# Second expert matmul widened to 512 moving columns over two PSUM banks, with the result evacuated by ScalarE and VectorE together

A Trainium2 kernel in raw Bass, reviewed for correctness before it was run.

## The reference

~~~python
import numpy as np
import jax
import jax.numpy as jnp
def _softmax(x, axis=-1):
    return jax.nn.softmax(x, axis=axis)
def _gelu(x):
    return jax.nn.gelu(x, approximate=True)
def _silu(x):
    return jax.nn.silu(x)
def _sigmoid(x):
    return jax.nn.sigmoid(x)
def _layernorm(x, axis=-1, eps=1e-05):
    m = jnp.mean(x, axis=axis, keepdims=True)
    v = jnp.var(x, axis=axis, keepdims=True)
    return (x - m) / jnp.sqrt(v + eps)
def _scatter_add(tgt, idx, src, axis=0):
    return tgt.at[idx].add(src)
def _segment_sum(src, seg, n):
    return jax.ops.segment_sum(src, seg, n)
kernel_name = 'mk_flamingo_gated_d1_seqx_r4_3bbf6c'
def setup_inputs(seed: int=0):
    np.random.seed(seed)
    _w = jnp.asarray
    def _rec_inputs():
        import jax
        import jax.numpy as jnp
        _rk = jax.random.key(seed)
        x = -0.0002928 + 1 * jax.random.normal(jax.random.fold_in(_rk, 1), (16, 256, 256), jnp.float32)
        _lenS = 256 - jax.random.randint(jax.random.fold_in(_rk, 7), (16,), 0, max(1, 256 // 4) + 1, jnp.int32)
        _lenS2 = 256 - jax.random.randint(jax.random.fold_in(_rk, 8), (16,), 0, max(1, 256 // 4) + 1, jnp.int32)
        _ctx_1024P = jax.random.normal(jax.random.fold_in(_rk, 11), (16, 16, 256), jnp.float32)
        _ctx_1024c = jax.random.dirichlet(jax.random.fold_in(_rk, 511), 0.3 * jnp.ones((16,), jnp.float32), (16, 256))
        _ctx_1024t = jnp.einsum('bsk,bkd->bsd', _ctx_1024c, _ctx_1024P)
        _ctx_1024t = _ctx_1024t * jax.lax.rsqrt(jnp.mean(jnp.square(_ctx_1024t)) + 1e-12) * 0.953939
        ctx_1024 = -1.39393e-06 + 0.999914 * (_ctx_1024t + 0.3 * jax.random.normal(jax.random.fold_in(_rk, 611), (16, 256, 256), jnp.float32))
        _g = jax.random.normal(jax.random.fold_in(_rk, 9001), (2, 1), jnp.float32)
        _g = jnp.sign(_g) * jnp.maximum(jnp.abs(_g), 1.0) + (_g == 0) * 1.0
        g_xattn = _g[0]
        g_ffn = _g[1]
        return (x, ctx_1024, g_xattn, g_ffn)
    x, ctx_1024, g_xattn, g_ffn = _rec_inputs()
    def _L0_xattn_setup():
        import math
        import jax, jax.numpy as jnp
        import numpy as np
        EMBED = 256
        HEADS = 16
        HDIM = EMBED // HEADS
        key = jax.random.key(seed)
        ks = jax.random.split(key, 11)
        N, L, E = (2, 512, EMBED)
        s = 1.0 / math.sqrt(E)
        return {'q': jax.random.normal(ks[0], (N, L, E), jnp.float32), 'k': jax.random.normal(ks[1], (N, L, E), jnp.float32), 'v': jax.random.normal(ks[2], (N, L, E), jnp.float32), 'Wq': jax.random.normal(ks[3], (E, E), jnp.float32) * s, 'bq': jnp.zeros((E,), jnp.float32), 'Wk': jax.random.normal(ks[4], (E, E), jnp.float32) * s, 'bk': jnp.zeros((E,), jnp.float32), 'Wv': jax.random.normal(ks[5], (E, E), jnp.float32) * s, 'bv': jnp.zeros((E,), jnp.float32), 'Wo': jax.random.normal(ks[6], (E, E), jnp.float32) * s, 'bo': jnp.zeros((E,), jnp.float32)}
    _L0_xattn_all = _L0_xattn_setup()
    _L0_xattn_in = {k: v for k, v in _L0_xattn_all.items() if k in ('Wq', 'bq', 'Wk', 'bk', 'Wv', 'bv', 'Wo', 'bo')}
    del _L0_xattn_all
    def _L0_ffn_setup():
        import jax, jax.numpy as jnp
        import numpy as np
        D_MODEL = 256
        NUM_EXPERTS = 8
        HIDDEN = 512
        TOP_K = 2
        SHARED_HIDDEN = 512
        BATCH, SEQ = (4, 512)
        key = jax.random.key(seed)
        ks = jax.random.split(key, 8)
        s = 1.0 / np.sqrt(D_MODEL)
        sh = 1.0 / np.sqrt(HIDDEN)
        return {'x': jax.random.normal(ks[0], (BATCH, SEQ, D_MODEL), dtype=jnp.float32), 'w_router': jax.random.normal(ks[1], (D_MODEL, NUM_EXPERTS), dtype=jnp.float32) * s, 'w1': jax.random.normal(ks[2], (NUM_EXPERTS, D_MODEL, HIDDEN), dtype=jnp.float32) * s, 'w3': jax.random.normal(ks[3], (NUM_EXPERTS, D_MODEL, HIDDEN), dtype=jnp.float32) * s, 'w2': jax.random.normal(ks[4], (NUM_EXPERTS, HIDDEN, D_MODEL), dtype=jnp.float32) * sh, 'ws1': jax.random.normal(ks[5], (D_MODEL, SHARED_HIDDEN), dtype=jnp.float32) * s, 'ws3': jax.random.normal(ks[6], (D_MODEL, SHARED_HIDDEN), dtype=jnp.float32) * s, 'ws2': jax.random.normal(ks[7], (SHARED_HIDDEN, D_MODEL), dtype=jnp.float32) * sh}
    _L0_ffn_all = _L0_ffn_setup()
    _L0_ffn_in = {k: v for k, v in _L0_ffn_all.items() if k in ('w_router', 'w1', 'w3', 'w2', 'ws1', 'ws3', 'ws2')}
    del _L0_ffn_all
    return {'x': x, 'ctx_1024': ctx_1024, 'g_xattn': g_xattn, 'g_ffn': g_ffn, 'L0_xattn_Wq': _L0_xattn_in['Wq'], 'L0_xattn_bq': _L0_xattn_in['bq'], 'L0_xattn_Wk': _L0_xattn_in['Wk'], 'L0_xattn_bk': _L0_xattn_in['bk'], 'L0_xattn_Wv': _L0_xattn_in['Wv'], 'L0_xattn_bv': _L0_xattn_in['bv'], 'L0_xattn_Wo': _L0_xattn_in['Wo'], 'L0_xattn_bo': _L0_xattn_in['bo'], 'L0_ffn_w_router': _L0_ffn_in['w_router'], 'L0_ffn_w1': _L0_ffn_in['w1'], 'L0_ffn_w3': _L0_ffn_in['w3'], 'L0_ffn_w2': _L0_ffn_in['w2'], 'L0_ffn_ws1': _L0_ffn_in['ws1'], 'L0_ffn_ws3': _L0_ffn_in['ws3'], 'L0_ffn_ws2': _L0_ffn_in['ws2']}
def reference(x, ctx_1024, g_xattn, g_ffn, L0_xattn_Wq, L0_xattn_bq, L0_xattn_Wk, L0_xattn_bk, L0_xattn_Wv, L0_xattn_bv, L0_xattn_Wo, L0_xattn_bo, L0_ffn_w_router, L0_ffn_w1, L0_ffn_w3, L0_ffn_w2, L0_ffn_ws1, L0_ffn_ws3, L0_ffn_ws2):
    import jax
    import jax.numpy as jnp
    def _L0_xattn_ref(q, k, v, Wq, bq, Wk, bk, Wv, bv, Wo, bo):
        import math
        import jax, jax.numpy as jnp
        import numpy as np
        EMBED = 256
        HEADS = 16
        HDIM = EMBED // HEADS
        N, L, E = q.shape
        h, d = (HEADS, HDIM)
        qh = (q @ Wq.T + bq).reshape(N, L, h, d)
        kh = (k @ Wk.T + bk).reshape(N, L, h, d)
        vh = (v @ Wv.T + bv).reshape(N, L, h, d)
        energy = jnp.einsum('nqhd,nkhd->nhqk', qh, kh)
        attn = jax.nn.softmax(energy / math.sqrt(d), axis=-1)
        out = jnp.einsum('nhql,nlhd->nhqd', attn, vh)
        out = out.transpose(0, 2, 1, 3).reshape(N, L, E)
        return out @ Wo.T + bo
    def _L0_ffn_ref(x, w_router, w1, w3, w2, ws1, ws3, ws2):
        import jax, jax.numpy as jnp
        import numpy as np
        D_MODEL = 256
        NUM_EXPERTS = 8
        HIDDEN = 512
        TOP_K = 2
        SHARED_HIDDEN = 512
        BATCH, SEQ = (4, 512)
        orig_shape = x.shape
        xf = x.reshape(-1, D_MODEL)
        T = xf.shape[0]
        logits = xf @ w_router
        scores = jax.nn.softmax(logits, axis=-1)
        expert_weights, expert_indices = jax.lax.top_k(scores, TOP_K)
        cw = jnp.zeros((T, NUM_EXPERTS), dtype=xf.dtype)
        cw = cw.at[jnp.arange(T)[:, None], expert_indices].add(expert_weights)
        h = jax.nn.silu(jnp.einsum('td,edh->teh', xf, w1)) * jnp.einsum('td,edh->teh', xf, w3)
        y = jnp.einsum('teh,ehd->ted', h, w2)
        moe_out = jnp.einsum('te,ted->td', cw, y)
        shared = jax.nn.silu(xf @ ws1) * (xf @ ws3) @ ws2
        out = shared / (TOP_K + 1) + moe_out * (TOP_K / (TOP_K + 1))
        return out.reshape(orig_shape)
    x = x + jnp.tanh(g_xattn[0]) * _L0_xattn_ref(_layernorm(x, axis=-1), ctx_1024, ctx_1024, L0_xattn_Wq, L0_xattn_bq, L0_xattn_Wk, L0_xattn_bk, L0_xattn_Wv, L0_xattn_bv, L0_xattn_Wo, L0_xattn_bo)
    x = x + jnp.tanh(g_ffn[0]) * _L0_ffn_ref(_layernorm(x, axis=-1), L0_ffn_w_router, L0_ffn_w1, L0_ffn_w3, L0_ffn_w2, L0_ffn_ws1, L0_ffn_ws3, L0_ffn_ws2)
    return x
_drawn_inputs = setup_inputs
def setup_inputs(seed=0):
    import zlib
    import numpy as np
    out = dict(_drawn_inputs(seed))
    spreads = {'L0_xattn_bq': (0.0, 0.39),
     'L0_xattn_bk': (0.0, 0.8),
     'L0_xattn_bv': (0.0, 0.1),
     'L0_xattn_bo': (0.0, 0.1)}
    factors = {}
    for name, (base, spread) in spreads.items():
        noise = np.random.default_rng([zlib.crc32(name.encode()), seed]).standard_normal(out[name].shape)
        drawn = base * np.exp(spread * noise) if base else spread * noise
        out[name] = jnp.asarray(drawn.astype(out[name].dtype))
    for name, factor in factors.items():
        out[name] = (out[name] * factor).astype(out[name].dtype)
    return out
~~~

## The kernel before

This version passed the check below.

Parts that the change does not touch are left out, as marked.

~~~python
from contextlib import ExitStack
import numpy as np
import concourse.bass as bass
from concourse import mybir
F32 = mybir.dt.float32
F32R = mybir.dt.float32r
I32 = mybir.dt.int32
U32 = mybir.dt.uint32
ALU = mybir.AluOpType
ACT = mybir.ActivationFunctionType
AX = mybir.AxisListType.X
P = 128
NB, L, E = 16, 256, 256
H, D = 16, 16
NX, HID = 8, 512
TC = L // P
EC = E // P
FC = HID // P
NTOK = NB * L
R = 3
RV = 4
RX = 7
RC = 2
AHEAD = 4
W_ORDER = (1, 0, 2, 3)
PAIRS = H // 2
HALF = PAIRS // 2
LATE = 2
ROWS = 64
GAP = ROWS // D
MROW = ROWS - 1
WP = 3
X2_PARTS = 4
PVW = 32
TR = 256
TS = TR // P
REG = NTOK + 2 * TR
NT = (2 * NTOK) // TR + 2 * NX
NR = NT + 1
assert NT - (2 * NTOK) // TR == NB
MIX_FROM = 2
EARLY = 6
WALL = (NX,) + tuple(range(NX))
SHARED = 2
SPLIT_AT = NB - 3
LAST_X = NB - AHEAD
BIAS_AT = {LAST_X: (LAST_X - 1, LAST_X), LAST_X + 1: (NB - 3, NB - 2, NB - 1)}
WSZ = 2 * EC * HID + FC * E
W3O, W2O = EC * HID, 2 * EC * HID
NST = NTOK // P
NS = NTOK // TR
XW = E + 1
QD = 32
FQ = E // (P // QD)
C_ID, C_UP, C_ONE, C_MROW = 0, P, 2 * P, 3 * P
C_EB = C_MROW + 1
C_TRI = C_EB + NX
C_THR = C_TRI + NX * NX
NTHR = NTOK // TR + 1
C_TI = C_THR + NTHR
C_MH = C_TI + NR
C_PAD = C_MH + 1
C_T2 = C_PAD + 1
C_T3 = C_T2 + NST
CW = C_T3 + NST
T_ROW, T_B, T_E, T_Z = 0, NR, NR + NX, NR + 2 * NX
T_N, T_L3, T_L1, T_L2 = T_Z + NX, T_Z + NX + 1, T_Z + NX + 2, T_Z + NX + 3
TW = T_L2 + 1
# ... lines 69 to 97 left out
def build(nc, x, ctxT, gates, wT, bqk, bv, bo, wr, wall, cst, out):
    with ExitStack() as keep:
        def sem(name):
            return keep.enter_context(nc.semaphore(name))
        def sb(stack, name, shape, dt=F32):
            return stack.enter_context(nc.sbuf_tensor(name, shape, dt))
        qk_d = nc.dram_tensor("qk_d", (R, 8, P, L), F32, kind="Internal").ap()
        xs_d = nc.dram_tensor("xs_d", (NX * REG, XW), F32, kind="Internal").ap()
        yd = nc.dram_tensor("y_d", (2 * NTOK + P, E), F32, kind="Internal").ap()
        xT_d = nc.dram_tensor("xT_d", (NB, P, EC * L), F32, kind="Internal").ap()
        x2_d = nc.dram_tensor("x2_d", (NB, P, TC * E), F32, kind="Internal").ap()
        K = sb(keep, "consts", [P, CW])
        ident = K[:, C_ID:C_ID + P]
        gt = sb(keep, "gates_sb", [P, 2])
        gate = sb(keep, "gate_tanh", [P, 2])
        gsc = sb(keep, "gate_scaled", [P, 2])
        acc = sb(keep, "mask_total", [P, TC, NX], F32R)
        counters = sb(keep, "counters", [P, 2, P], F32R)
        wraw = sb(keep, "w_raw", [P, WSZ])
        w_h0 = sb(keep, "w_h0", [P, WSZ], F32R)
        w_l0 = sb(keep, "w_l0", [P, WSZ], F32R)
        tab = sb(keep, "table", [1, TW], I32)
        spare_v = sb(keep, "spare_v", [P, 1])
        spare_p = sb(keep, "spare_p", [P, 2])
        zero = sb(keep, "zero_rows", [P, XW])
        wts = sb(keep, "router_wts", [P, NST, 2])
        with ExitStack() as a:
            wt_h = sb(a, "wt_h", [P, 3, EC, E], F32R)
            wt_l = sb(a, "wt_l", [P, 3, EC, E], F32R)
            bqk_s = sb(a, "bqk_s", [P, 4])
# ... lines 128 to 176 left out
        with ExitStack() as m:
            xsT = [sb(m, f"xsT_{i}", [P, EC, TR]) for i in range(2)]
            xg_h = sb(m, "xg_h", [P, EC, TR], F32R)
            xg_l = sb(m, "xg_l", [P, EC, TR], F32R)
            sg = sb(m, "sg", [P, FC, TR])
            gg = sb(m, "gg", [P, FC, TR])
            gT_h = sb(m, "gT_h", [P, FC, TR], F32R)
            gT_l = sb(m, "gT_l", [P, FC, TR], F32R)
            ysh = sb(m, "y_shared", [P, EARLY, TS * E])
            with ExitStack() as w:
                w_h, w_l = [], []
                for i in range(2):
                    w_h.append(sb(w, f"w_h{i + 1}", [P, WSZ], F32R))
                    w_l.append(sb(w, f"w_l{i + 1}", [P, WSZ], F32R))
                w_h.append(w_h0)
                w_l.append(w_l0)
            yg = sb(m, "y_pairs", [P, NB, TS, 2, E])
            x2a = sb(m, "x2_all", [P, NB, TS * E])
            xq = sb(m, "xq", [P, TR // QD, FQ])
            y_s = sb(m, "y_s", [P, TS, E])
            go = sb(m, "go", [P, 2])
            to = sb(m, "y_rows", [P, TS], I32)
            dlt = sb(m, "list_shift", [P, NX])
            o_o = [sb(m, f"oo_{i}", [P, TS, E]) for i in range(2)]
            cnt = sb(m, "cnt", [P, NX])
            tge = sb(m, "tge", [P, NX, NTHR])
            ntl = sb(m, "ntl", [P, NX])
            tend = sb(m, "tend", [P, NX])
            tgt = sb(m, "tgt", [P, NR, NX])
            tpr = sb(m, "tpr", [P, NR, NX])
            tpe = sb(m, "tpe", [P, NX, NX])
            te_n = sb(m, "te_n", [P, NR])
            tb_n = sb(m, "tb_n", [P, NR])
            tabf = sb(m, "tabf", [P, TW])
        fin_h, fin_l = (u[0][:, 0:FC * TR].rearrange("p (f t) -> p f t", f=FC) for u in (w_h, w_l))
        SS = keep.enter_context(nc.psum_tensor("bank_ss", [P, 1024], F32))
        SM = keep.enter_context(nc.psum_tensor("bank_sm", [P, 1024], F32))
        bank = [SS[:, 0:512], SS[:, 512:1024], SM[:, 0:512], SM[:, 512:1024]]
        bank += [keep.enter_context(nc.psum_tensor(f"bank{i}", [P, 512], F32)) for i in range(4, 8)]
        T2, T0, T1 = bank[5], bank[6], bank[7]
        OT = [bank[4][:, 0:L], bank[4][:, L:2 * L]]
        V_RAMP, Q_RAMP = bank[4], T1
        mT_p, lg_p, rk_p = T0[0:H, 0:L], T1[:, 0:TC * NX], T2[:, 0:TC * NX]
        rk_tail = bank[4][:, 0:TC * NX]
        lg_tail = T2[:, TC * NX:2 * TC * NX]
        first_mT = (mT[0:2 * HALF, :], oT_h[0:2 * HALF, 0, :])
        psX, psY, psH1, psH3 = bank[4], bank[5], bank[2:4], bank[0:2]
        k_in = sem("k_in"); wt_in = [sem(f"wt_in{w}") for w in range(4)]; wth_ok = sem("wth_ok"); wtl_ok = sem("wtl_ok"); few_in = sem("few_in"); bqk_in = sem("bqk_in")
        zero_ok = sem("zero_ok"); q_zero = [sem(f"q_zero{i}") for i in range(R)]; k_init = [sem(f"k_init{i}") for i in range(R)]; v_init = sem("v_init"); gate_ok = sem("gate_ok"); count_ok = sem("count_ok"); bo_ps = sem("bo_ps"); gbo_ok = sem("gbo_ok")
# ... lines 226 to 239 left out
        xn2T_ps = sem("xn2T_ps"); xn2T_ok = sem("xn2T_ok"); lg_ps = sem("lg_ps"); lgc_ok = sem("lgc_ok"); pos_ok = sem("pos_ok"); lgd_ok = sem("lgd_ok")
        ex_ok = sem("ex_ok"); oh_ok = sem("oh_ok"); rk_ps = sem("rk_ps"); slot_ok = sem("slot_ok")
        sc_done = [sem(f"sc_done{k}") for k in range(2)]; acc_ok = sem("acc_ok")
        chain = sem("chain")
        cnt_ps = sem("cnt_ps"); tab_ok = sem("tab_ok"); ends_ok = sem("ends_ok"); z_first = sem("z_first"); z_done = sem("z_done");
        w_in = [sem(f"w_in{i}") for i in range(WP)]; w_used = sem("w_used"); w_ok = sem("w_ok")
        xg_in = sem("xg_in"); xs_in = [sem(f"xs_in{i}") for i in range(2)]; xt_ok = sem("xt_ok"); xh_ok = sem("xh_ok"); xl_ok = sem("xl_ok")
        h1_ps = sem("h1_ps"); h3_ps = sem("h3_ps"); sg_ok = sem("sg_ok"); g_ok = sem("g_ok")
        gh_ok = sem("gh_ok"); gl_ok = sem("gl_ok"); w2_ps = sem("w2_ps"); last_up = sem("last_up"); last_sg = sem("last_sg"); last_g = sem("last_g"); last_gh = sem("last_gh"); last_gl = sem("last_gl"); last_w2 = sem("last_w2"); last_mix = sem("last_mix"); last_st = sem("last_st")
        y_ok = sem("y_ok"); y_st = sem("y_st"); to_in = sem("to_in"); go_ok = sem("go_ok"); tok_ok = sem("tok_ok"); x2_in = sem("x2_in")
        yg_in = [sem(f"yg_in{i}") for i in range(NB)]
        spare_ok = sem("spare_ok"); mix_ok = sem("mix_ok"); o_st = [sem(f"o_st{i}") for i in range(2)]
        block = keep.enter_context(nc.Block())
        def iterations(e, one):
            for i in range(-AHEAD, NB):
                one(i)
        def by_scalar(batch):
            return batch.b < NB - 3
        def among_first(batch, n):
            return batch.b < n
        def exp_bank(b, pv):
            return SM if b == NB - 1 and pv % 2 or b == NB - 2 and pv == PAIRS - 1 else SS
        def q_bank(A):
            return Q_RAMP if among_first(A, R) else T2
# ... lines 264 to 269 left out
        def clear_behind(e, lists, done):
            for k in lists:
                z = e.value_load(tab[0:1, T_Z + k:T_Z + k + 1], min_val=0, max_val=NX * REG - 2 * TR)
                e.dma_start(xs_d[bass.ds(z, 2 * TR), :].rearrange("(t p) d -> p t d", p=P),
                            zero[:, :].unsqueeze(1).to_broadcast([P, 2 * TS, XW])).then_inc(done, 16)
        def mixed_at(j):
            first = max(0, 2 * (j - EARLY - MIX_FROM))
# ... lines 277 to 282 left out
        def _(sp):
# ... lines 284 to 423 left out
            def load_rows(u):
                r = tile_row(u)
                moved(sp, y_st, u * 32)
                sp.dma_start(to[:, :].unsqueeze(2), parts(xs_d, r, TR)[:, :, E:XW].bitcast(I32), allow_slow_non_contiguous=True).then_inc(to_in, 16)
            load_routed(2)
            load_shared(EARLY)
# ... lines 430 to 461 left out
            sp.wait_ge(o_st[1], 16 * (NB // 2 - 1))
            sp.wait_ge(last_st, 16 * TS)
        @block.tensor
        def _(pe):
            def three(out, lhs, rhs, n, first=True, last=True):
                r = None
                for k in range(n):
# ... lines 469 to 476 left out
            def half_up(p, ps, off, done):
                for f in range(FC):
                    def weights(k):
                        at = slice(off + k * HID + f * P, off + k * HID + (f + 1) * P)
                        return w_h[p][:, at], w_l[p][:, at]
                    r = three(ps[f // 2][:, f % 2 * TR:(f % 2 + 1) * TR], weights,
                              lambda k: (xg_h[:, k, :], xg_l[:, k, :]), EC)
                r.then_inc(done, 1)
            def up1(g, p):
                pe.wait_ge(xl_ok, g + 1)
                moved(pe, sg_ok, g)
                half_up(p, psH1, 0, h1_ps)
            def up3(g, p):
                moved(pe, g_ok, g)
                half_up(p, psH3, W3O, h3_ps)
            def down(g, p):
                pe.wait_ge(gl_ok, g + 1)
                pe.wait_ge(y_ok, g + 1)
                for t in range(TS):
                    r = three(psY[:, t * E:(t + 1) * E], lambda k: (gT_h[:, k, t * P:(t + 1) * P], gT_l[:, k, t * P:(t + 1) * P]),
                              lambda k: (w_h[p][:, W2O + k * E:W2O + (k + 1) * E],
                                         w_l[p][:, W2O + k * E:W2O + (k + 1) * E]), FC)
                r.then_inc(w2_ps, 1)
            def keep_warm(at, n):
                for k in range(n):
                    pe.matmul(at, wt_h[:, 1, 0, 0:P], wt_h[:, 1, :, :].rearrange("p c n -> p (c n)"), start=True, stop=True)
            def keep_late(n):
                for k in range(n):
                    pe.matmul(T2[:, 0:2 * P], counters[:, 0, :], counters[:, :, :].rearrange("p n q -> p (n q)"), start=True, stop=True)
            def scores_to_exp(V, pv):
                if pv == 0 and V.b == 0:
# ... lines 508 to 556 left out
            def project(bnk, w, oc, src_h, src_l, done):
                three(bnk[:, oc * L:(oc + 1) * L],
                      lambda k: (wt_h[:, w, k, oc * P:(oc + 1) * P], wt_l[:, w, k, oc * P:(oc + 1) * P]),
                      lambda k: (src_h[:, k, :], src_l[:, k, :]), EC).then_inc(done, 1)
            def project_rows(bnk, t, src_h, src_l, high, rest, done):
                three(bnk[:, t * E:(t + 1) * E],
                      lambda k: (src_h[:, k, t * P:(t + 1) * P], src_l[:, k, t * P:(t + 1) * P]),
                      lambda k: (high[:, k, :], rest[:, k, :]), EC).then_inc(done, 1)
            def turn_max(C, S2):
                pe.wait_ge(mx_ok, C.n(PAIRS, PAIRS))
# ... lines 567 to 746 left out
            down(0, SHARED)
            up1(2, SHARED)
            turn_norm(x15)
            up3(2, SHARED)
            logits(x15, lg_p)
            down(1, SHARED)
            rank(x15, rk_tail)
            for g in range(3, EARLY):
                up1(g, SHARED)
                if g == 3:
                    pe.wait_ge(acc_ok, NB)
                    pe.matmul(T0[:, 0:NX], counters[:, 1, :], acc[:, 0, :], start=True, stop=True).then_inc(cnt_ps, 1)
                up3(g, SHARED)
                down(g - 1, SHARED)
            def tile(g, p, before):
                up1(g, p)
                up3(g, p)
                down(g - 1, before)
            def value(column, k, least, most):
                return pe.value_load(tab[0:1, bass.ds(k + column, 1)], min_val=least, max_val=most)
            def expert(k, p, before, tb, ends):
                pe.wait_ge(w_ok, k * WP + 2 * WP)
                tile(tb, p, before)
                te = ends if isinstance(ends, list) else [value(T_E, k + i, EARLY + 2, EARLY + NT) for i in range(ends)]
                with pe.Fori(tb + 1, te[0]) as g:
                    tile(g, p, p)
                return te
            pe.wait_ge(tab_ok, 1)
            expert(0, 0, SHARED, EARLY, 1)
            with pe.Fori(0, (NX - 2) // 2) as kk:
                k = 2 * kk + 1
                ends = expert(k, 1, 0, value(T_B, k, EARLY + 2, EARLY + NT - 2), 2)
                expert(k + 1, 0, 1, ends[0], ends[1:])
            end, = expert(NX - 1, 1, 0, value(T_B, NX - 1, EARLY + 2, EARLY + NT - 2), 1)
            tile(end, SHARED, 1)
            with pe.Fori(end + 1, end + (NB - 1 - EARLY)) as g:
                tile(g, SHARED, SHARED)
            final = end + (NB - 1 - EARLY)
            pe.wait_ge(xl_ok, final + 1)
            pe.wait_ge(sg_ok, final)
            pe.wait_ge(g_ok, final)
            for n in range(2):
                for ps, off in ((psH1, 0), (psH3, W3O)):
                    for f in (2 * n, 2 * n + 1):
                        r = three(ps[n][:, f % 2 * TR:(f % 2 + 1) * TR],
                                  lambda k: (w_h[SHARED][:, off + k * HID + f * P:off + k * HID + (f + 1) * P],
                                             w_l[SHARED][:, off + k * HID + f * P:off + k * HID + (f + 1) * P]),
                                  lambda k: (xg_h[:, k, :], xg_l[:, k, :]), EC)
                r.then_inc(last_up, 1)
# ... lines 796 to 806 left out
        def _(act):
            act.sem_inc(y_ok, 1)
            def high_weights(w):
                act.wait_ge(wt_in[w], 16)
                act.activation(wt_h[:, w, :, :] if w < 3 else wo_h[:, :, :], wt_raw[:, w, :].rearrange("p (c n) -> p c n", c=EC), ACT.Copy).then_inc(wth_ok, 1)
            def high_context(Eb):
                act.wait_ge(c_in, Eb.n(16, 16))
                moved(act, v_ps, Eb.n(2, -2 * (RC - 1)))
                act.activation(c_h[Eb.c_slot][:, :, :], c_s[:, :, :], ACT.Copy).then_inc(ch_ok, 1)
            def clear_k(i):
                act.activation(k4[i][:, :, :], K[:, C_MROW:C_MROW + 1].unsqueeze(2).to_broadcast([P, H // 2, L]), ACT.Copy).then_inc(k_init[i], 1)
            def clear_q(i):
                act.activation(q4[i][:, :, :], zero[:, 0:1].unsqueeze(2).to_broadcast([P, H // 2, L]), ACT.Copy).then_inc(q_zero[i], 1)
            act.wait_ge(zero_ok, 1)
            high_context(Batch(0))
# ... lines 822 to 831 left out
            def head_out(V, g):
                if V:
                    act.wait_ge(pv_ps, V.n(4, g + 1))
                    moved(act, oq_ps, V.n(2, -2))
                    act.activation(oT_s[V.b % 2][:, g, :], OT[g % 2], ACT.Copy).then_inc(ot_ok, 1)
            def from_bank(dst, bnk, ps, b, used, count, done):
                act.wait_ge(ps, b.n(1, 1))
                moved(act, used, count)
                act.activation(dst[:, :, :], bnk[:, :].rearrange("p (c t) -> p c t", c=EC), ACT.Copy).then_inc(done, 1)
            def first_max(half):
                act.wait_ge(mT_ps, half + 1)
                act.activation(first_mT[half], T0[0:2 * HALF, 0:L], ACT.Copy, scale=-1.0).then_inc(mT_ok, 1)
            def out_high(S):
                from_bank(oT_h, T0, oT_ps, S, op_ps, S.n(2), oTh_ok)
# ... lines 846 to 857 left out
            def one(i):
                Eb, A, F, C, S, S2, S3 = (stage(i, k) for k in (4, 3, 2, 0, -1, -2, -3))
                def q_or_k(side, bnk, ps, half):
# ... lines 861 to 872 left out
                    r.then_inc(((qH_ok, qh_ok), (kH_ok, kh_ok))[side][half], 1)
                def before(p):
                    if p == 0 and F:
                        act.wait_ge(v_ps, F.n(2, 2))
                        moved(act, pv_ps, F.n(4, -4 * (RV - 1)))
                        act.activation(v_s[F.v_slot][:, :, :, 0:D], (V_RAMP if among_first(F, R) else T2)[:, :].rearrange("p (t h d) -> p t h d", t=TC, h=H),
                                       ACT.Copy).then_inc(vr_ok, 1)
                    if p == 0 and C and among_first(C, 1):
                        first_max(1)
                    if p == 0 and C and not among_first(C, 1):
                        act.wait_ge(mT_ps, C.n(1, 2))
                        act.wait_ge(first_mrow, 32)
                        moved(act, mrow, C.n(32))
                        act.activation(mT[:, :], mT_p, ACT.Copy, scale=-1.0).then_inc(mT_ok, 1)
                    if p == HALF + 2 and i == -1:
                        first_max(0)
# ... lines 889 to 904 left out
                def behind(p):
# ... lines 906 to 920 left out
                    if i == SPLIT_AT and p in (1, 3, 5):
                        n = p // 2
                        act.wait_ge(w_in[n], 16)
                        act.activation(w_h0[:, part(n)], wraw[:, part(n)], ACT.Copy).then_inc(w_used, 1)
                    if i == NB - 1 and p == 1:
                        x_high_shared(0, 0)
# ... lines 927 to 937 left out
                if A and among_first(A, 1):
                    act.wait_ge(few_in, 64)
                    act.activation(gate[:, :], gt[:, :], ACT.Tanh).then_inc(gate_ok, 1)
                    act.activation(counters[:, :, :].rearrange("p n q -> p (n q)"), K[:, C_UP:C_UP + 2 * P], ACT.Copy).then_inc(count_ok, 1)
            def x_high_shared(j, g):
                act.wait_ge(xs_in[j % 2], 16 * (j // 2) + 16)
                moved(act, h3_ps, g)
                act.activation(xg_h[:, :, :], xsT[j % 2][:, :, :], ACT.Copy).then_inc(xh_ok, 1)
            def x_high_routed(g):
                act.wait_ge(xt_ok, g + 1)
                act.wait_ge(h3_ps, g)
                act.activation(xg_h[:, :, :], psX[:, :].rearrange("p (c t) -> p c t", c=EC), ACT.Copy).then_inc(xh_ok, 1)
            def silu(g):
                act.wait_ge(h1_ps, g + 1)
                moved(act, g_ok, g)
                for n in range(2):
                    r = act.activation(sg[:, 2 * n:2 * n + 2, :].rearrange("p f t -> p (f t)"), psH1[n][:, :], ACT.Silu)
                r.then_inc(sg_ok, 1)
            def g_high(g):
                act.wait_ge(g_ok, g + 1)
                moved(act, w2_ps, g)
                act.activation(gT_h[:, :, :], gg[:, :, :], ACT.Copy).then_inc(gh_ok, 1)
            def y_early(g):
                act.wait_ge(w2_ps, g + 1)
                act.activation(ysh[:, g, :], psY[:, :], ACT.Copy).then_inc(y_ok, 1)
            def y_before(g, sent):
                act.wait_ge(w2_ps, g)
                moved(act, y_st, sent * 32)
                act.activation(y_s[:, :, :].rearrange("p t d -> p (t d)"), psY[:, :], ACT.Copy).then_inc(y_ok, 1)
            iterations(act, one)
            x13, x14, x15 = (Batch(NB - k) for k in (3, 2, 1))
            probs(x15, PAIRS - 2)
            norm_out(x13)
            head_out(x15, 2)
            probs(x15, PAIRS - 1)
            head_out(x15, 3)
            silu(0)
            x_high_shared(1, 1)
# ... lines 976 to 999 left out
            for b in (x13, x14, x15):
                router_exp(b)
            act.wait_ge(tab_ok, 1)
            last = act.value_load(tab[0:1, T_L1:T_L1 + 1], min_val=EARLY + 2 * NX - 1, max_val=EARLY + NT - 1)
            total = act.value_load(tab[0:1, T_N:T_N + 1], min_val=2 * NX, max_val=NT)
            last2 = act.value_load(tab[0:1, T_L2:T_L2 + 1], min_val=2 * NX - 2, max_val=NT - 2)
            end = act.value_load(tab[0:1, T_E + NX - 1:T_E + NX], min_val=EARLY + 2 * NX, max_val=EARLY + NT)
            silu(EARLY + 1)
            x_high_routed(EARLY + 2)
            y_before(EARLY + 1, 0)
            g_high(EARLY + 1)
            with act.Fori(1, last2) as u:
                silu(u + (EARLY + 1))
                x_high_routed(u + (EARLY + 2))
                y_before(u + (EARLY + 1), u)
                g_high(u + (EARLY + 1))
            silu(last)
            x_high_shared(EARLY, end)
            y_before(last, last2)
            g_high(last)
            for j in range(EARLY, NB - 1):
                silu(end + (j - EARLY))
                x_high_shared(j + 1, end + (j + 1 - EARLY))
                if j == EARLY:
                    y_before(end, last2 + 1)
                g_high(end + (j - EARLY))
            act.wait_ge(g_ok, end + (NB - 1 - EARLY))
            for n in range(2):
                act.wait_ge(last_up, n + 1)
                act.activation(sg[:, 2 * n:2 * n + 2, :].rearrange("p f t -> p (f t)"), psH1[n][:, :], ACT.Silu).then_inc(last_sg, 1)
                act.wait_ge(last_g, n + 1)
                act.activation(fin_h[:, 2 * n:2 * n + 2, :], gg[:, 2 * n:2 * n + 2, :], ACT.Copy).then_inc(last_gh, 1)
        @block.vector
        def _(v):
            seen = {"k": 0}
            def mark(ins):
                seen["k"] += 1
                ins.then_inc(chain, 1)
            def settle(apart=False):
                v.wait_ge(chain, seen["k"])
                if apart:
# ... lines 1041 to 1054 left out
            def weights_low(first, count):
                for n, w in list(enumerate(W_ORDER))[first:first + count]:
                    v.wait_ge(wth_ok, n + 1)
                    rest, high = (wt_l[:, w], wt_h[:, w]) if w < 3 else (wo_l[:, :, :], wo_h[:, :, :])
                    v.tensor_tensor(rest, wt_raw[:, w, :].rearrange("p (c n) -> p c n", c=EC), high.bitcast(F32), ALU.subtract).then_inc(wtl_ok, 1)
            def scale_gates():
                v.wait_ge(gate_ok, 1)
# ... lines 1062 to 1072 left out
            clear_v(0)
            def low(dst, ps, high):
                return v.tensor_tensor(dst, ps, high.bitcast(F32), ALU.subtract)
            def stats(src, st):
# ... lines 1077 to 1163 left out
            def one(i):
# ... lines 1165 to 1168 left out
                def variance_ahead():
                    moved(v, xn_ok, Eb.n())
                    mean_and_variance(bst, bmv)
                    add_eps(bmv, var1_ok)
                def before(p):
                    if p == 2 and S3:
                        best_two(S3, lg_p)
# ... lines 1176 to 1183 left out
                def behind(p):
# ... lines 1185 to 1212 left out
                    if i == NB - 1 and p in (0, 1, 3):
                        n = (0, 1, None, 2)[p]
                        v.wait_ge(w_used, n + 1)
                        v.tensor_tensor(w_l0[:, part(n)], wraw[:, part(n)], w_h0[:, part(n)].bitcast(F32), ALU.subtract).then_inc(w_ok, 1)
                    if i == NB - 1 and p == 2:
                        x_low_shared(0, 0)
# ... lines 1219 to 1238 left out
            def x_low_shared(j, g):
                v.wait_ge(xh_ok, g + 1)
                low(xg_l[:, :, :], xsT[j % 2][:, :, :], xg_h[:, :, :]).then_inc(xl_ok, 1)
            def turn_rows(g):
                v.wait_ge(xg_in, g * 64 + 64)
                v.wait_ge(xl_ok, g)
                v.transpose(psX[:, :].rearrange("p (c t q) -> p c t q", c=EC, q=QD),
                            xq[:, :, :].rearrange("p t (c j) -> p c t j", c=EC)).then_inc(xt_ok, 1)
            def x_low_routed(g):
                v.wait_ge(xh_ok, g + 1)
                low(xg_l[:, :, :], psX[:, :].rearrange("p (c t) -> p c t", c=EC), xg_h[:, :, :]).then_inc(xl_ok, 1)
            def gated(g):
                v.wait_ge(sg_ok, g + 1)
                v.wait_ge(h3_ps, g + 1)
                moved(v, gl_ok, g)
                for n in range(2):
                    r = v.tensor_tensor(gg[:, 2 * n:2 * n + 2, :].rearrange("p f t -> p (f t)"),
                                        sg[:, 2 * n:2 * n + 2, :].rearrange("p f t -> p (f t)"), psH3[n][:, :], ALU.mult)
                r.then_inc(g_ok, 1)
            def g_low(g):
                v.wait_ge(gh_ok, g + 1)
                low(gT_l[:, :, :], gg[:, :, :], gT_h[:, :, :]).then_inc(gl_ok, 1)
            iterations(v, one)
            x13, x14, x15 = (Batch(NB - k) for k in (3, 2, 1))
            best_two(x13, lg_tail)
            masks(x13)
            residual(x14)
            residual_stats(x14)
            residual_variance(x14)
            norm(x14)
            positions(x13, rk_tail)
            list_slots(x13)
# ... lines 1271 to 1295 left out
            link(v.tensor_tensor(tabf[:, T_Z:T_Z + NX], cnt[:, :], K[:, C_EB:C_EB + NX], ALU.add))
            v.tensor_copy(tab[0:1, T_Z:T_Z + NX], tabf[0:1, T_Z:T_Z + NX]).then_inc(ends_ok, 1)
            gated(3)
            x_low_shared(4, 4)
# ... lines 1300 to 1325 left out
            v.tensor_copy(tab[0:1, 0:T_Z], tabf[0:1, 0:T_Z])
            v.tensor_copy(tab[0:1, T_N:TW], tabf[0:1, T_N:TW]).then_inc(tab_ok, 1)
            g_low(4)
            v.wait_ge(pos_ok, NB)
            turn_rows(EARLY)
            gated(5)
            x_low_routed(EARLY)
            g_low(5)
            v.wait_ge(tab_ok, 1)
            last = v.value_load(tab[0:1, T_L1:T_L1 + 1], min_val=EARLY + 2 * NX - 1, max_val=EARLY + NT - 1)
            end = v.value_load(tab[0:1, T_E + NX - 1:T_E + NX], min_val=EARLY + 2 * NX, max_val=EARLY + NT)
            turn_rows(EARLY + 1)
            x_low_routed(EARLY + 1)
            gated(EARLY)
            g_low(EARLY)
            for b in (x13, x14, x15):
                score_sum(b)
                score_weights(b)
            with v.Fori(EARLY + 1, last) as g:
                turn_rows(g + 1)
                x_low_routed(g + 1)
                gated(g)
                g_low(g)
            def add_early(j):
                r = v.scalar_tensor_tensor(x2a[:, j, :], ysh[:, j, :], gsc[:, 0:1], x2a[:, j, :], ALU.mult, ALU.add)
                mark(r)
            def add_late(j):
                v.wait_ge(w2_ps, end + (j + 1 - EARLY))
                v.scalar_tensor_tensor(x2a[:, j, :], psY[:, :], gsc[:, 0:1], x2a[:, j, :], ALU.mult, ALU.add).then_inc(y_ok, 1)
            def mix(b):
                v.wait_ge(yg_in[b], 16)
                if b >= EARLY:
                    v.wait_ge(y_ok, end + (b + 2 - EARLY))
                for t in range(TS):
                    r = v.scalar_tensor_tensor(yg[:, b, t, 0, :], yg[:, b, t, 0, :], wts[:, TS * b + t, 0:1],
                                               x2a[:, b, t * E:(t + 1) * E], ALU.mult, ALU.add)
                link(r)
# ... lines 1363 to 1367 left out
            def add_pair(b, k):
                v.wait_ge(yg_in[b], 16)
                settle()
                for t in range(TS):
                    at = x2a[:, b, t * E:(t + 1) * E]
                    r = v.scalar_tensor_tensor(at, yg[:, b, t, k, :], wts[:, TS * b + t, k:k + 1], at, ALU.mult, ALU.add)
                mark(r)
            PAIR_AT = {NB - 5: (NB - 1, 0), NB - 4: (NB - 1, 1), NB - 3: (NB - 2, 0), NB - 2: (NB - 2, 1)}
            x_low_shared(EARLY, end)
            gated(last)
            g_low(last)
            v.wait_ge(x2_in, 16 * X2_PARTS)
            for j in range(EARLY // 2):
                add_early(j)
            for j in range(EARLY, NB):
                if j + 1 < NB:
                    x_low_shared(j + 1, end + (j + 1 - EARLY))
                    gated(end + (j - EARLY))
                    if j in PAIR_AT:
                        add_pair(*PAIR_AT[j])
                    g_low(end + (j - EARLY))
                else:
                    v.wait_ge(gl_ok, end + (j - EARLY))
                    for n in range(2):
                        v.wait_ge(last_up, n + 1)
                        v.wait_ge(last_sg, n + 1)
                        v.tensor_tensor(gg[:, 2 * n:2 * n + 2, :].rearrange("p f t -> p (f t)"),
                                        sg[:, 2 * n:2 * n + 2, :].rearrange("p f t -> p (f t)"), psH3[n][:, :], ALU.mult).then_inc(last_g, 1)
                        v.wait_ge(last_gh, n + 1)
                        low(fin_l[:, 2 * n:2 * n + 2, :], gg[:, 2 * n:2 * n + 2, :], fin_h[:, 2 * n:2 * n + 2, :]).then_inc(last_gl, 1)
# ... lines 1398 to 1407 left out
            settle()
            v.wait_ge(w2_ps, end + (b + 1 - EARLY))
            v.wait_ge(o_st[b % 2], (b // 2) * 16)
            v.scalar_tensor_tensor(o_o[b % 2][:, :, :].rearrange("p t d -> p (t d)"), psY[:, :], gsc[:, 0:1], x2a[:, b, :], ALU.mult, ALU.add).then_inc(mix_ok, 1)
            b = NB - 1
            v.wait_ge(o_st[b % 2], (b // 2) * 16)
# ... lines 1414 to 1418 left out
        def _(po):
# ... lines 1420 to 1422 left out
            def cut(k, p, tiles=None, which=range(WP)):
                for i in which:
                    po.wait_ge(w_in[i], 16 * (k + 1))
                    if tiles is not None and i == 0:
                        po.wait_ge(w2_ps, tiles)
                    po.tensor_copy(w_h[p][:, part(i)], wraw[:, part(i)]).then_inc(w_used, 1)
                    po.wait_ge(w_used, k * WP + i + 1)
                    for half in range(2):
# ... lines 1431 to 1449 left out
            def scatter(S3, k):
# ... lines 1451 to 1455 left out
                own = (C_T2, C_T3)[k] + S3.n(TC)
                po.tensor_copy(xn2_s[S3.slot][:, :, E].bitcast(I32), K[:, own:own + TC]).then_inc(tok_ok, 1)
                po.wait_ge(tok_ok, S3.n(2, k + 1))
                carry(S3.n(2, k))
                for t in range(TC):
# ... lines 1461 to 1463 left out
            def one(i):
                Eb, A, S2, S3, S4 = (stage(i, k) for k in (4, 3, -2, -3, -4))
                def leave_low(side, high_ok, done):
                    po.wait_ge(high_ok, A.n(1, 1))
                    high, rest = (qk_s[:, 4 * side + 2 * half:4 * side + 2 * half + 2, :] for half in range(2))
                    po.tensor_tensor(rest, rest.bitcast(F32), high.bitcast(F32), ALU.subtract).then_inc(done, 1)
                if S2 and S2.b <= LAST_X - 2:
                    add_bias(S2)
# ... lines 1472 to 1536 left out
            def scatter_y(g):
                po.wait_ge(to_in, g * 16 + 16)
                po.wait_ge(y_ok, g + 2)
                po.wait_ge(go_ok, g)
                po.tensor_tensor(go[:, 1:2], go[:, 0:1], go[:, 0:1], ALU.add).then_inc(go_ok, 1)
                for t in range(TS):
                    po.indirect_dma_start(
                        out=yd, out_offset=bass.IndirectOffsetOnAxis(ap=to[:, t:t + 1].bitcast(U32), axis=0),
                        in_=y_s[:, t, :], in_offset=None).then_inc(y_st, 16)
            po.sem_inc(go_ok, EARLY - 1)
            po.memset(go[:, :], 0.0).then_inc(go_ok, 1)
            for e in range(NX):
                tb = po.value_load(tab[0:1, T_B + e:T_B + e + 1], min_val=EARLY, max_val=EARLY + NT - 2)
# ... lines 1550 to 1558 left out
                if e < X2_PARTS:
                    n = NB // X2_PARTS
                    po.wait_ge(x2_st, NB * 16)
                    po.dma_start(x2a[:, e * n:(e + 1) * n, :], x2_d[e * n:(e + 1) * n].rearrange("b p d -> p b d")).then_inc(x2_in, 16)
            total = po.value_load(tab[0:1, T_N:T_N + 1], min_val=2 * NX, max_val=NT)
            po.wait_ge(y_st, total * 32)
            po.wait_ge(go_ok, total + EARLY)
            po.tensor_tensor(go[:, 1:2], go[:, 0:1], go[:, 0:1], ALU.add).then_inc(go_ok, 1)
            for b in range(NB):
                po.dma_start(yg[:, b], yd[2 * TR * b:2 * TR * (b + 1), :].rearrange("(t p k) d -> p t k d", t=TS, k=2)).then_inc(yg_in[b], 16)
def kernel(**inputs):
    import numpy as _np
# ... lines 1571 to 1574 left out
    P_ = 128
# ... lines 1576 to 1599 left out
    args = [nc.dram_tensor(k, v.shape, _mybir.dt.from_np(v.dtype), kind="ExternalInput").ap() for k, v in arrays.items()]
    o = nc.dram_tensor("out", (NTOK, E), _mybir.dt.float32, kind="ExternalOutput").ap()
# ... lines 1602 to 1605 left out
~~~

## The change

The routed experts' down projection multiplies the high part of the activations by the high and low weights in one 512-column matmul per k, instead of two 256-column ones. To allow this, the high and low weights share one tensor `[P, 2, WSZ]`, and the output for each token half fills one bank of the new pair `Y2`. The correction from the low activations accumulates onto the first 256 columns only. ScalarE copies the second half of each bank to `y_b`, and VectorE adds the first half to it and writes `y_s` for the scatter.

~~~diff
--- before.py
+++ after.py
@@ -113,10 +113,10 @@
         gsc = sb(keep, "gate_scaled", [P, 2])
         acc = sb(keep, "mask_total", [P, TC, NX], F32R)
         counters = sb(keep, "counters", [P, 2, P], F32R)
         wraw = sb(keep, "w_raw", [P, WSZ])
-        w_h0 = sb(keep, "w_h0", [P, WSZ], F32R)
-        w_l0 = sb(keep, "w_l0", [P, WSZ], F32R)
+        w0 = sb(keep, "w0", [P, 2, WSZ], F32R)
+        w_h0, w_l0 = w0[:, 0, :], w0[:, 1, :]
         tab = sb(keep, "table", [1, TW], I32)
         spare_v = sb(keep, "spare_v", [P, 1])
         spare_p = sb(keep, "spare_p", [P, 2])
         zero = sb(keep, "zero_rows", [P, XW])
@@ -183,18 +183,15 @@
             gT_h = sb(m, "gT_h", [P, FC, TR], F32R)
             gT_l = sb(m, "gT_l", [P, FC, TR], F32R)
             ysh = sb(m, "y_shared", [P, EARLY, TS * E])
             with ExitStack() as w:
-                w_h, w_l = [], []
-                for i in range(2):
-                    w_h.append(sb(w, f"w_h{i + 1}", [P, WSZ], F32R))
-                    w_l.append(sb(w, f"w_l{i + 1}", [P, WSZ], F32R))
-                w_h.append(w_h0)
-                w_l.append(w_l0)
+                w_hl = [sb(w, f"w_hl{i + 1}", [P, 2, WSZ], F32R) for i in range(2)] + [w0]
+                w_h, w_l = [u[:, 0, :] for u in w_hl], [u[:, 1, :] for u in w_hl]
             yg = sb(m, "y_pairs", [P, NB, TS, 2, E])
             x2a = sb(m, "x2_all", [P, NB, TS * E])
             xq = sb(m, "xq", [P, TR // QD, FQ])
             y_s = sb(m, "y_s", [P, TS, E])
+            y_b = sb(m, "y_rest", [P, TS, E])
             go = sb(m, "go", [P, 2])
             to = sb(m, "y_rows", [P, TS], I32)
             dlt = sb(m, "list_shift", [P, NX])
             o_o = [sb(m, f"oo_{i}", [P, TS, E]) for i in range(2)]
@@ -211,9 +208,13 @@
         fin_h, fin_l = (u[0][:, 0:FC * TR].rearrange("p (f t) -> p f t", f=FC) for u in (w_h, w_l))
         SS = keep.enter_context(nc.psum_tensor("bank_ss", [P, 1024], F32))
         SM = keep.enter_context(nc.psum_tensor("bank_sm", [P, 1024], F32))
         bank = [SS[:, 0:512], SS[:, 512:1024], SM[:, 0:512], SM[:, 512:1024]]
-        bank += [keep.enter_context(nc.psum_tensor(f"bank{i}", [P, 512], F32)) for i in range(4, 8)]
+        bank.append(keep.enter_context(nc.psum_tensor("bank4", [P, 512], F32))[:, :])
+        Y2 = keep.enter_context(nc.psum_tensor("bank56", [P, 1024], F32))
+        bank += [Y2[:, 0:512], Y2[:, 512:1024]]
+        bank.append(keep.enter_context(nc.psum_tensor("bank7", [P, 512], F32))[:, :])
+        y_parts = [Y2[:, :].rearrange("p (t s d) -> p t s d", t=TS, s=2)[:, :, n, :] for n in range(2)]
         T2, T0, T1 = bank[5], bank[6], bank[7]
         OT = [bank[4][:, 0:L], bank[4][:, L:2 * L]]
         V_RAMP, Q_RAMP = bank[4], T1
         mT_p, lg_p, rk_p = T0[0:H, 0:L], T1[:, 0:TC * NX], T2[:, 0:TC * NX]
@@ -245,9 +246,9 @@
         w_in = [sem(f"w_in{i}") for i in range(WP)]; w_used = sem("w_used"); w_ok = sem("w_ok")
         xg_in = sem("xg_in"); xs_in = [sem(f"xs_in{i}") for i in range(2)]; xt_ok = sem("xt_ok"); xh_ok = sem("xh_ok"); xl_ok = sem("xl_ok")
         h1_ps = sem("h1_ps"); h3_ps = sem("h3_ps"); sg_ok = sem("sg_ok"); g_ok = sem("g_ok")
         gh_ok = sem("gh_ok"); gl_ok = sem("gl_ok"); w2_ps = sem("w2_ps"); last_up = sem("last_up"); last_sg = sem("last_sg"); last_g = sem("last_g"); last_gh = sem("last_gh"); last_gl = sem("last_gl"); last_w2 = sem("last_w2"); last_mix = sem("last_mix"); last_st = sem("last_st")
-        y_ok = sem("y_ok"); y_st = sem("y_st"); to_in = sem("to_in"); go_ok = sem("go_ok"); tok_ok = sem("tok_ok"); x2_in = sem("x2_in")
+        y_ok = sem("y_ok"); yb_ok = sem("yb_ok"); y_st = sem("y_st"); to_in = sem("to_in"); go_ok = sem("go_ok"); tok_ok = sem("tok_ok"); x2_in = sem("x2_in")
         yg_in = [sem(f"yg_in{i}") for i in range(NB)]
         spare_ok = sem("spare_ok"); mix_ok = sem("mix_ok"); o_st = [sem(f"o_st{i}") for i in range(2)]
         block = keep.enter_context(nc.Block())
         def iterations(e, one):
@@ -488,11 +489,24 @@
                 half_up(p, psH1, 0, h1_ps)
             def up3(g, p):
                 moved(pe, g_ok, g)
                 half_up(p, psH3, W3O, h3_ps)
-            def down(g, p):
+            def down(g, p, wide=False):
                 pe.wait_ge(gl_ok, g + 1)
                 pe.wait_ge(y_ok, g + 1)
+                if wide:
+                    for t in range(TS):
+                        def high(k):
+                            return pe.matmul(Y2[:, t * 2 * E:(t + 1) * 2 * E].rearrange("p (s d) -> p s d", s=2), gT_h[:, k, t * P:(t + 1) * P],
+                                             w_hl[p][:, :, W2O + k * E:W2O + (k + 1) * E], start=k == 0, stop=k == FC - 1)
+                        high(0)
+                        for k in range(FC):
+                            pe.matmul(Y2[:, t * 2 * E:t * 2 * E + E], gT_l[:, k, t * P:(t + 1) * P],
+                                      w_h[p][:, W2O + k * E:W2O + (k + 1) * E], start=False, stop=False, skip_group_check=True)
+                            if k + 1 < FC:
+                                r = high(k + 1)
+                    r.then_inc(w2_ps, 1)
+                    return
                 for t in range(TS):
                     r = three(psY[:, t * E:(t + 1) * E], lambda k: (gT_h[:, k, t * P:(t + 1) * P], gT_l[:, k, t * P:(t + 1) * P]),
                               lambda k: (w_h[p][:, W2O + k * E:W2O + (k + 1) * E],
                                          w_l[p][:, W2O + k * E:W2O + (k + 1) * E]), FC)
@@ -757,17 +771,17 @@
                     pe.wait_ge(acc_ok, NB)
                     pe.matmul(T0[:, 0:NX], counters[:, 1, :], acc[:, 0, :], start=True, stop=True).then_inc(cnt_ps, 1)
                 up3(g, SHARED)
                 down(g - 1, SHARED)
-            def tile(g, p, before):
+            def tile(g, p, before, wide=True):
                 up1(g, p)
                 up3(g, p)
-                down(g - 1, before)
+                down(g - 1, before, wide)
             def value(column, k, least, most):
                 return pe.value_load(tab[0:1, bass.ds(k + column, 1)], min_val=least, max_val=most)
             def expert(k, p, before, tb, ends):
                 pe.wait_ge(w_ok, k * WP + 2 * WP)
-                tile(tb, p, before)
+                tile(tb, p, before, before != SHARED)
                 te = ends if isinstance(ends, list) else [value(T_E, k + i, EARLY + 2, EARLY + NT) for i in range(ends)]
                 with pe.Fori(tb + 1, te[0]) as g:
                     tile(g, p, p)
                 return te
@@ -779,9 +793,9 @@
                 expert(k + 1, 0, 1, ends[0], ends[1:])
             end, = expert(NX - 1, 1, 0, value(T_B, NX - 1, EARLY + 2, EARLY + NT - 2), 1)
             tile(end, SHARED, 1)
             with pe.Fori(end + 1, end + (NB - 1 - EARLY)) as g:
-                tile(g, SHARED, SHARED)
+                tile(g, SHARED, SHARED, False)
             final = end + (NB - 1 - EARLY)
             pe.wait_ge(xl_ok, final + 1)
             pe.wait_ge(sg_ok, final)
             pe.wait_ge(g_ok, final)
@@ -959,12 +973,11 @@
                 act.activation(gT_h[:, :, :], gg[:, :, :], ACT.Copy).then_inc(gh_ok, 1)
             def y_early(g):
                 act.wait_ge(w2_ps, g + 1)
                 act.activation(ysh[:, g, :], psY[:, :], ACT.Copy).then_inc(y_ok, 1)
-            def y_before(g, sent):
+            def y_rest(g):
                 act.wait_ge(w2_ps, g)
-                moved(act, y_st, sent * 32)
-                act.activation(y_s[:, :, :].rearrange("p t d -> p (t d)"), psY[:, :], ACT.Copy).then_inc(y_ok, 1)
+                act.activation(y_b[:, :, :], y_parts[1], ACT.Copy).then_inc(yb_ok, 1)
             iterations(act, one)
             x13, x14, x15 = (Batch(NB - k) for k in (3, 2, 1))
             probs(x15, PAIRS - 2)
             norm_out(x13)
@@ -1005,24 +1018,24 @@
             last2 = act.value_load(tab[0:1, T_L2:T_L2 + 1], min_val=2 * NX - 2, max_val=NT - 2)
             end = act.value_load(tab[0:1, T_E + NX - 1:T_E + NX], min_val=EARLY + 2 * NX, max_val=EARLY + NT)
             silu(EARLY + 1)
             x_high_routed(EARLY + 2)
-            y_before(EARLY + 1, 0)
+            y_rest(EARLY + 1)
             g_high(EARLY + 1)
             with act.Fori(1, last2) as u:
                 silu(u + (EARLY + 1))
                 x_high_routed(u + (EARLY + 2))
-                y_before(u + (EARLY + 1), u)
+                y_rest(u + (EARLY + 1))
                 g_high(u + (EARLY + 1))
             silu(last)
             x_high_shared(EARLY, end)
-            y_before(last, last2)
+            y_rest(last)
             g_high(last)
             for j in range(EARLY, NB - 1):
                 silu(end + (j - EARLY))
                 x_high_shared(j + 1, end + (j + 1 - EARLY))
                 if j == EARLY:
-                    y_before(end, last2 + 1)
+                    y_rest(end)
                 g_high(end + (j - EARLY))
             act.wait_ge(g_ok, end + (NB - 1 - EARLY))
             for n in range(2):
                 act.wait_ge(last_up, n + 1)
@@ -1257,8 +1270,12 @@
                 r.then_inc(g_ok, 1)
             def g_low(g):
                 v.wait_ge(gh_ok, g + 1)
                 low(gT_l[:, :, :], gg[:, :, :], gT_h[:, :, :]).then_inc(gl_ok, 1)
+            def y_sum(copied, sent):
+                v.wait_ge(yb_ok, copied)
+                moved(v, y_st, sent)
+                v.tensor_tensor(y_s[:, :, :], y_parts[0], y_b[:, :, :], ALU.add).then_inc(y_ok, 1)
             iterations(v, one)
             x13, x14, x15 = (Batch(NB - k) for k in (3, 2, 1))
             best_two(x13, lg_tail)
             masks(x13)
@@ -1340,13 +1357,20 @@
             g_low(EARLY)
             for b in (x13, x14, x15):
                 score_sum(b)
                 score_weights(b)
-            with v.Fori(EARLY + 1, last) as g:
-                turn_rows(g + 1)
-                x_low_routed(g + 1)
-                gated(g)
-                g_low(g)
+            last2 = v.value_load(tab[0:1, T_L2:T_L2 + 1], min_val=2 * NX - 2, max_val=NT - 2)
+            turn_rows(EARLY + 2)
+            x_low_routed(EARLY + 2)
+            gated(EARLY + 1)
+            y_sum(1, 0)
+            g_low(EARLY + 1)
+            with v.Fori(1, last2) as u:
+                turn_rows(u + (EARLY + 2))
+                x_low_routed(u + (EARLY + 2))
+                gated(u + (EARLY + 1))
+                y_sum(u + 1, u * 32)
+                g_low(u + (EARLY + 1))
             def add_early(j):
                 r = v.scalar_tensor_tensor(x2a[:, j, :], ysh[:, j, :], gsc[:, 0:1], x2a[:, j, :], ALU.mult, ALU.add)
                 mark(r)
             def add_late(j):
@@ -1374,8 +1398,9 @@
                 mark(r)
             PAIR_AT = {NB - 5: (NB - 1, 0), NB - 4: (NB - 1, 1), NB - 3: (NB - 2, 0), NB - 2: (NB - 2, 1)}
             x_low_shared(EARLY, end)
             gated(last)
+            y_sum(last2 + 1, last2 * 32)
             g_low(last)
             v.wait_ge(x2_in, 16 * X2_PARTS)
             for j in range(EARLY // 2):
                 add_early(j)
@@ -1384,8 +1409,10 @@
                     x_low_shared(j + 1, end + (j + 1 - EARLY))
                     gated(end + (j - EARLY))
                     if j in PAIR_AT:
                         add_pair(*PAIR_AT[j])
+                    if j == EARLY:
+                        y_sum(last2 + 2, (last2 + 1) * 32)
                     g_low(end + (j - EARLY))
                 else:
                     v.wait_ge(gl_ok, end + (j - EARLY))
                     for n in range(2):
~~~

## The check

The check is the build for the chip, then a run in the instruction-level simulator with its race detector on. The run must end, and the outputs must be finite and agree with the reference within bounds. The ways it can end:

A. it passes
B. a data race: two accesses to the same memory (SBUF, PSUM or DRAM) that nothing orders, a PSUM bank conflict among them
C. a semaphore race: a wait that different increments can meet, or an increment or clear that is not ordered with a wait and can change what the wait sees
D. deadlock or hang: instructions wait on each other for ever, whether the build finds the cycle, the simulator stops, or the run times out
E. NaN or inf turns up in an output or on the way
F. wrong values: finite, but they differ from the reference by more than the check allows
G. a read of memory that was never written or still holds another tile's data, or an access out of bounds
H. the build refuses the kernel: no space, an operand or instruction that the hardware rules do not allow, or a check of the builder such as low-precision accumulation
I. the chip stops the program with an error

## The review, before the run

**Y2, completion of the wide `down` (riskiest).** PE writes Y2, ScalarE reads `y_parts[1]` and VectorE reads `y_parts[0]`. The only announcement is `r.then_inc(w2_ps, 1)`, so the question is which matmul `r` names.

With FC = 4 the issue order for each `t` is high(0), low(0), high(1), low(1), high(2), low(2), high(3), low(3). `r` is assigned only in `if k + 1 < FC: r = high(k + 1)`, so its last value is high(3) of t = 1. The pass k = 3 then issues one more `pe.matmul(Y2[:, t * 2 * E:t * 2 * E + E], gT_l...)`, which is bound to nothing. For t = 1 it accumulates into `Y2[:, 512:768]`, the first half of bank 6, after the instruction that raises `w2_ps`.

Consumers of that signal:
- `y_rest(g)` waits only for `w2_ps >= g`, then reads `Y2[:, 256:512]` and `Y2[:, 768:1024]`. The second range is in bank 6, on the same partitions that low(3) is writing. The Trainium skill's PSUM page calls a TensorE write against a ScalarE read of one bank and quadrant a collision, even at disjoint columns.
- `y_sum` waits for `yb_ok`, which descends from the same early `w2_ps`. It reads `Y2[:, 512:768]`, exactly the bytes low(3) writes.

Nothing else closes the gap. VectorE's other waits on PE before `y_sum` are `h3_ps >= g + 1` in `gated(g)`, and up3(g) is issued before down(g-1). The next PE increment after low(3) is `h1_ps` of up1(g+1), which neither reader waits for at this point. `y_ok` orders the read before the next down, not low(3) before the read. In practice the ScalarE copy probably delays VectorE past low(3), but that is timing and not order. The same gap covers low(3)'s reads of `gT_l`.

**Semaphore counts.** `yb_ok` reaches 1 from `y_rest(EARLY + 1)`, last2 after the loop, then last2 + 1 and last2 + 2. The `y_sum` waits are 1, u + 1, last2 + 1 and last2 + 2, which match. `y_st` thresholds 0, u*32, last2*32 and (last2 + 1)*32 equal the old ones. The peeled VectorE loop runs 1 + (last2 - 1) = last2 trips, as before, since last = last2 + EARLY + 1.

**y_ok.** ScalarE's `y_early` increments precede VectorE's first `y_sum` through `yb_ok`. down(6) needs 7, which is the initial 1 plus 6 early ones. No mixed satisfaction is seen.

**y_b reuse.** `y_rest(g+1)` needs w2_ps = g+1. That follows down(g)'s `y_ok >= g + 1`, hence the previous `y_sum`. Safe.

**Deadlock.** ScalarE issues `x_high` before `y_rest`, and VectorE does `gated` before `y_sum`, so `y_rest(g)` and `g_high(g)` can both proceed. down(g-1) needs only earlier `g_low` and `y_sum`. No cycle.

**Bank 6 reuse.** The count in `T0[:, 0:NX]` is consumed before `tab_ok`, which PE awaits before the experts. Wide is off where `before` is SHARED and in the shared tail, so `y_early` and `add_late` still see the narrow `psY` layout.

**Build rules.** The output is 512 fp32, exactly one bank. F32R with 512 moving columns already occurs in `keep_warm`. `y_sum` has one PSUM input. The visible tiles of `keep` and `m` come to about 188 KiB per partition, y_b's 2 KiB included. `w_l[0]` stays 12288 bytes after `w_h[0]`, so the `fin_h`/`fin_l` aliases do not move. Tiles after `y_b` shift by 2 KiB over the earlier phase's storage, which the shown code cannot fully close.

**Accumulation and numerics.** high(0) with start covers the whole bank, so later low matmuls add onto written columns. The low matmuls carry `skip_group_check=True`. The same three products are summed, so rounding changes only slightly.

**Least trust:** the `r.then_inc(w2_ps, 1)` of the wide branch.

A 4%, B 87%, C 2%, D 1%, E 0.5%, F 2%, G 1%, H 2%, I 0.5%

Forecast: B

## The result

The version failed with a data race.

~~~text
PsumBankConflict: PSUM bank conflict (core 0): Activation READ(bank56) and the earlier PE WRITE(bank56) both use PSUM bank 6, partitions 0-31, and nothing orders them: the earlier instruction is PE instruction #3331 and engine Activation is only synchronized with PE instructions through #3330. Two engines may not access one 2048-byte PSUM bank within the same 32-partition quadrant at the same time, reads included and whether or not their bytes overlap (here partitions 0-127 on PE and 0-127 on Activation): the bank is one single-ported RAM per partition and the hardware does not arbitrate. On trn2 the NEFF runs to completion and NRT reports TRAINIUM_NC_ERROR_TYPE_PSUM_COLLISION (NRT_EXEC_COMPLETED_WITH_ERR, code 1004), a colliding read can return corrupted data and a colliding Activation or DVE write is mostly dropped; measured for every pairing of a PE write, an Activation read or write and a DVE read or write in one block, clean across quadrants and across banks. Order the two with a semaphore wait, or put them on different banks. (neuron-cc's scheduler fences such pairs, in a pass concourse does not run; Tile serializes the accesses to each PSUM bank.)
Prior Instruction I-5825 :  PE Matmult out=[dt.float32@bank56_set+512:[[1024, 128], [1, 256]]] in=[dt.float32r@w_hl1_set+2816:[[6144, 128], [1, 256]], dt.float32r@gT_l_set+896:[[1024, 128], [1, 128]]] start_tensor_calc=False stop_tensor_calc=False tile_size=(128, 128) tile_position=(0, 0) 
Current Instruction I-7991 : ACT Activation wait:S[w2_ps]>=7 out=[dt.float32@y_rest_set:[[512, 128], [1, 512]]] in=[dt.float32@bank56_set+256:[[1024, 128], [512, 2], [1, 256]], 0, 1, 0] func=ActivationFunctionType.Copy  update:S[yb_ok]++1
~~~

## The repair

A later version passed the same check. Against the failing version:

~~~diff
--- before.py
+++ after.py
@@ -492,24 +492,24 @@
                 half_up(p, psH3, W3O, h3_ps)
             def down(g, p, wide=False):
                 pe.wait_ge(gl_ok, g + 1)
                 pe.wait_ge(y_ok, g + 1)
                 if wide:
                     for t in range(TS):
                         def high(k):
                             return pe.matmul(Y2[:, t * 2 * E:(t + 1) * 2 * E].rearrange("p (s d) -> p s d", s=2), gT_h[:, k, t * P:(t + 1) * P],
                                              w_hl[p][:, :, W2O + k * E:W2O + (k + 1) * E], start=k == 0, stop=k == FC - 1)
-                        high(0)
                         for k in range(FC):
+                            if k < FC - 1:
+                                high(k)
                             pe.matmul(Y2[:, t * 2 * E:t * 2 * E + E], gT_l[:, k, t * P:(t + 1) * P],
                                       w_h[p][:, W2O + k * E:W2O + (k + 1) * E], start=False, stop=False, skip_group_check=True)
-                            if k + 1 < FC:
-                                r = high(k + 1)
+                        r = high(FC - 1)
                     r.then_inc(w2_ps, 1)
                     return
                 for t in range(TS):
                     r = three(psY[:, t * E:(t + 1) * E], lambda k: (gT_h[:, k, t * P:(t + 1) * P], gT_l[:, k, t * P:(t + 1) * P]),
                               lambda k: (w_h[p][:, W2O + k * E:W2O + (k + 1) * E],
                                          w_l[p][:, W2O + k * E:W2O + (k + 1) * E]), FC)
                 r.then_inc(w2_ps, 1)
             def keep_warm(at, n):
                 for k in range(n):
~~~

## Why

**The fault.** In the wide branch of `down`, the matmul that carries the signal is not the last matmul that writes the bank. FC is 4, so for each `t` the issue order is high(0), low(0), high(1), low(1), high(2), low(2), high(3), low(3). `r` is set only by `r = high(k + 1)` under `if k + 1 < FC`, so it ends on high(3) of `t = 1`. The pass `k = 3` then issues one more low matmul, and nothing holds its result. `r.then_inc(w2_ps, 1)` therefore announces the tile one matmul too early.

**The message, by the numbers.** The prior instruction writes `bank56_set+512`, 256 columns wide. With E = 256 that is `Y2[:, t * 2 * E:t * 2 * E + E]` at `t = 1`. Its weights start at 2816 = W2O + 3·256 with W2O = 2048, so `k = 3`. Its `gT_l` offset is 896 = 3·256 + 128, again `k = 3`, `t = 1`. This is the trailing low matmul, PE #3331. Activation is synchronized only through #3330, which matches high(3) just before it.

The reader waits for `S[w2_ps]>=7`. Six narrow downs, `down(0)` to `down(5)`, give the first six increments. The seventh is `down(6)`, the first wide one, issued in the first trip of expert 0's loop (g = 7). The reader is `y_rest(EARLY + 1)`, the call ahead of ScalarE's loop.

It reads columns 256–511 and 768–1023 of `bank56`. The second run lies in the same bank as the write to 512–767. The bytes are disjoint, but bank and quadrants are shared, and that is the conflict reported.

**What else hung on the early signal.** These follow from the code and were not reported by the run:
- `y_sum` reads columns 512–767, the very bytes of the late matmul, and is ordered only through `yb_ok`, which descends from the same `w2_ps`.
- `g_high` waits on `w2_ps` before the chain that lets `g_low` rewrite `gT_l`, which the late matmul reads.
- Pool's `cut` waits on `w2_ps` too, but that wait precedes the rewrite of parts 0 and 1 of `w_h[p]`, and the late matmul reads part 2, so it is not one of these.

**The repair.** Two edits act together. `if k < FC - 1: high(k)` leaves out the last high matmul inside the loop, and `r = high(FC - 1)` issues it after every low matmul. The order becomes high(0), low(0), high(1), low(1), high(2), low(2), low(3), high(3). The increment now sits on the last matmul of `t = 1`. The Trainium skill's TensorE page says matmuls complete in program order, so this one increment covers all earlier writes and operand reads.

This cures the fault and does not merely silence the check: no PE write of the tile is left after the signal. The same move brings the matmul with `stop` to the true end of the group.

Moving `high(0)` into the loop changes nothing in the order. The reordering at `t = 0` was not needed for the race either, since that low matmul already preceded all of `t = 1`. The `wide` flag, `w_hl`, `y_b`, `yb_ok` and `y_sum` are unchanged by the repair, and that version passed.

A smaller edit would keep the old order and bind `r` to the last low matmul. Not run.

**Not settled.** The message names one conflict, so it does not show which of the other dependents would have been reported next.

## On a chip

It could do harm: the Trainium skill's PSUM page reports a TensorE write against a ScalarE read of one bank and quadrant as a `PSUM_COLLISION`, also at disjoint columns, ending with status 1004 and possibly corrupted read data. Whether the two overlap in time here is not shown. ScalarE reads 256 elements of the other bank first, so the late matmul may often be done by then, but no line guarantees it.

## The review in hindsight

The review named the cause and the letter. The deciding step was to write out the issue order for FC = 4 and ask which matmul `r` names: "its last value is high(3) of t = 1. The pass k = 3 then issues one more `pe.matmul(Y2[:, t * 2 * E:t * 2 * E + E], gT_l...)`, which is bound to nothing." From there it worked out that ScalarE's second range, `Y2[:, 768:1024]`, shares bank 6 with the write to `Y2[:, 512:768]`, which is the reported pair.

It also looked for another order that might close the gap. It checked `h3_ps`, the next `h1_ps` and `y_ok`, and found that none of them puts the late matmul before the reads. That separated order from likely timing, and the message confirms it: synchronized through #3330, conflict with #3331. No real flaw shows against the run.

## What to carry to other kernels

When a loop over matmuls is interleaved or software-pipelined, write out the issue order of the last trip and check that the increment sits on the last instruction issued. A variable assigned under a condition may keep an earlier instruction's handle. Matmuls complete in program order, so an increment on the last one covers the whole group, while an increment one earlier leaves a write open. In PSUM, judge such a gap by bank and quadrant: a reader of other columns in the same bank and quadrant can conflict as well.
